# A change to a kernel

A Trainium2 kernel in raw Bass. Each change is traced through the code before it is run; then its result is given, and at the end why.

## The inputs

From the reference program:

~~~python
kernel_name = 'mk_xattn_seq_d1_seqx_r4_2f63df'
_drawn_inputs = setup_inputs
def setup_inputs(seed: int=0):
    np.random.seed(seed)
    _w = jnp.asarray
    def _rec_inputs():
        import jax
        import jax.numpy as jnp
        _rk = jax.random.key(seed)
        x = -0.0003929 + 0.9999 * jax.random.normal(jax.random.fold_in(_rk, 1), (8, 512, 256), jnp.float32)
        _lenS = 512 - jax.random.randint(jax.random.fold_in(_rk, 7), (8,), 0, max(1, 512 // 4) + 1, jnp.int32)
        _lenS2 = 512 - jax.random.randint(jax.random.fold_in(_rk, 8), (8,), 0, max(1, 512 // 4) + 1, jnp.int32)
        _ctx_1024P = jax.random.normal(jax.random.fold_in(_rk, 11), (8, 16, 256), jnp.float32)
        _ctx_1024c = jax.random.dirichlet(jax.random.fold_in(_rk, 511), 0.3 * jnp.ones((16,), jnp.float32), (8, 512))
        _ctx_1024t = jnp.einsum('bsk,bkd->bsd', _ctx_1024c, _ctx_1024P)
        _ctx_1024t = _ctx_1024t * jax.lax.rsqrt(jnp.mean(jnp.square(_ctx_1024t)) + 1e-12) * 0.953939
        ctx_1024 = 0.000227908 + 0.99994 * (_ctx_1024t + 0.3 * jax.random.normal(jax.random.fold_in(_rk, 611), (8, 512, 256), jnp.float32))
        itok_BxS_0_255 = jax.random.randint(jax.random.fold_in(_rk, 12), (8, 512), 0, 64, jnp.int32)
        return (x, ctx_1024, itok_BxS_0_255)
    x, ctx_1024, itok_BxS_0_255 = _rec_inputs()
    def _L0_xattn_setup():
        import jax, jax.numpy as jnp
        import numpy as np
        import math
        EPS_RMS = 1.1920929e-07
        EPS_DEN = 1e-06
        def rmsnorm(x, gamma):
            ms = jnp.mean(x * x, axis=-1, keepdims=True)
            return x * jax.lax.rsqrt(ms + EPS_RMS) * gamma
        key = jax.random.key(seed)
        ks = jax.random.split(key, 8)
        B, T, K, D = (4, 1024, 64, 256)
        x_tokens = jax.random.normal(ks[0], (B, T, D), dtype=jnp.float32)
        ctx = jax.random.normal(ks[1], (B, K, D), dtype=jnp.float32)
        idx = jnp.sort(jax.random.randint(ks[2], (B, T), 0, K), axis=-1)
        s = 1.0 / math.sqrt(D)
        Wq = jax.random.normal(ks[3], (D, D), dtype=jnp.float32) * s
        Wk = jax.random.normal(ks[4], (D, D), dtype=jnp.float32) * s
        Wv = jax.random.normal(ks[5], (D, D), dtype=jnp.float32) * s
        Wo = jax.random.normal(ks[6], (D, D), dtype=jnp.float32) * s
        return {'x_tokens': x_tokens, 'ctx': ctx, 'ctx_index_per_token': idx, 'gamma_q': jnp.ones((D,), jnp.float32), 'gamma_kv': jnp.ones((D,), jnp.float32), 'Wq': Wq, 'Wk': Wk, 'Wv': Wv, 'Wo': Wo}
    _L0_xattn_all = _L0_xattn_setup()
    _L0_xattn_in = {k: v for k, v in _L0_xattn_all.items() if k in ('gamma_q', 'gamma_kv', 'Wq', 'Wk', 'Wv', 'Wo')}
    del _L0_xattn_all
    return {'x': x, 'ctx_1024': ctx_1024, 'itok_BxS_0_255': itok_BxS_0_255, 'L0_xattn_gamma_q': _L0_xattn_in['gamma_q'], 'L0_xattn_gamma_kv': _L0_xattn_in['gamma_kv'], 'L0_xattn_Wq': _L0_xattn_in['Wq'], 'L0_xattn_Wk': _L0_xattn_in['Wk'], 'L0_xattn_Wv': _L0_xattn_in['Wv'], 'L0_xattn_Wo': _L0_xattn_in['Wo']}
def setup_inputs(seed=0):
    import zlib
    import numpy as np
    out = dict(_drawn_inputs(seed))
    spreads = {'L0_xattn_gamma_q': (1.0, 0.2), 'L0_xattn_gamma_kv': (1.0, 0.2)}
    factors = {}
    for name, (base, spread) in spreads.items():
        noise = np.random.default_rng([zlib.crc32(name.encode()), seed]).standard_normal(out[name].shape)
        drawn = base * np.exp(spread * noise) if base else spread * noise
        out[name] = jnp.asarray(drawn.astype(out[name].dtype))
    for name, factor in factors.items():
        out[name] = (out[name] * factor).astype(out[name].dtype)
    return out
~~~

## The kernel

This version passes the check below. Parts that the changes do not touch are left out, as marked.

~~~python
from contextlib import ExitStack
import concourse.bass as bass
from concourse import mybir
F32 = mybir.dt.float32
F32R = mybir.dt.float32r
I32 = mybir.dt.int32
ALU = mybir.AluOpType
ACT = mybir.ActivationFunctionType
AX = mybir.AxisListType
B, S, D, H = 8, 512, 256, 16
HD = D // H
P = 128
KC = D // P
TPB = S // P
NT = B * TPB
NP = NT // 2
WIN = 3
BLK = 64
ROWS = BLK + WIN - 1
NBLK = S // BLK + 2
EPS_RMS = 1.1920929e-07
# ... lines 22 to 24 left out
AHEAD = 2
LAG = TPB
WARM = 5
PARTS = ((0, 0), (1, 0), (0, 1))
# ... lines 29 to 39 left out
    for sem, n in waits:
        eng.wait_ge(sem, n)
def over_batches(eng, body, alone=1):
    for b in range(alone):
        body(b)
    with eng.Fori(alone, B - AHEAD) as b:
# ... lines 46 to 54 stand in the diff
            return stack.enter_context(nc.sbuf_tensor(name, shape, dt))
        def pb(name, shape):
            return stack.enter_context(nc.psum_tensor(name, shape, F32))
        def sem(name):
            return stack.enter_context(nc.semaphore(name))
        wq_hl = sb("wq_hl", [P, 2, KC, D], F32R)
        wkv_hl = sb("wkv_hl", [P, 2, KC, 2 * D], F32R)
# ... lines 62 to 66 left out
        ones = sb("ones", [P, P])
# ... lines 68 to 87 left out
        spread_mv = sb("spread_mv", [P, S], F32R)
# ... lines 89 to 91 left out
        idx_bc = sb("idx_bc", [P, S], I32)
# ... lines 93 to 113 stand in the diff
        q_sb = sb("q_sb", [P, 2, 2 * D])
# ... lines 115 to 135 left out
        wq_raw = v_tile[:, TPB - 1, 0:KC * D].rearrange("p (k n) -> p k n", k=KC)
# ... lines 137 to 144 stand in the diff
        a_ps = pb("a_ps", [P, 512])
        o_ps = pb("o_ps", [P, 512])
        kv_ps = pb("kv_ps", [P, 512])
        k_win = k_ps[:, :, :].rearrange("p a b -> p (a b)")
        v_win = v_ps[:, :, :].rearrange("p a b -> p (a b)")
        first_keys = (a_ps[:, 0:D], o_ps[:, 0:D], kv_ps[:, 0:D])
        first_values = (v_ps[:, 0, 0:D], v_ps[:, 1, 0:D], a_ps[:, D:2 * D])
        shifted_ps = q_ps[:, 384:384 + WIN]
        last_banks = (a_ps, v_ps[:, 0, :])
# ... lines 154 to 160 stand in the diff
        wq_here = sem("wq_here")
# ... lines 162 to 176 left out
        ctx_first = sem("ctx_first")
        ctx_loaded = sem("ctx_loaded")
        ctx_var = sem("ctx_var")
        ctx_root = sem("ctx_root")
        rms_step = sem("rms_step")
        ctx_rms = sem("ctx_rms")
        cT_high = sem("cT_high")
        cT_split = sem("cT_split")
        kv_ready = sem("kv_ready")
        hi_ready = sem("hi_ready")
        lo_ready = sem("lo_ready")
        table_loaded = sem("table_loaded")
# ... lines 189 to 192 left out
        spread_zero = sem("spread_zero")
# ... lines 194 to 196 left out
        spread_done = sem("spread_done")
# ... lines 198 to 203 stand in the diff
        first_cT_high = sem("first_cT_high")
# ... lines 205 to 214 left out
        tile_k = sem("tile_k")
        tile_v = sem("tile_v")
        tile_prod = sem("tile_prod")
# ... lines 218 to 290 left out
        def _(sp):
# ... lines 292 to 309 left out
            def place_table(u, slot):
                dst = table[:, slot, :, :]
                for j in range(WIN):
                    sp.dma_start(dst[0:BLK, j, :].bitcast(F32), kv_hi[j:j + BLK, :].bitcast(F32)).then_inc(table_loaded, 16)
                sp.wait_ge(lo_ready, u + 1)
                for j in range(WIN):
                    sp.dma_start(dst[BLK:P, j, :].bitcast(F32), kv_lo[j:j + BLK, :].bitcast(F32)).then_inc(table_loaded, 16)
            def near():
# ... lines 318 to 320 left out
                                 x_sb[:, 2 * g:2 * g + 2, :]).then_inc(stored, 16)
# ... lines 322 to 332 stand in the diff
                    if g % 2 == 0 and g // 2 + 1 < B:
# ... lines 334 to 390 left out
        def _(pool):
# ... lines 392 to 398 left out
            for j in range(WIN):
                last = nc.gpsimd.affine_select(out=shift[:, j, :].rearrange("p (h r) -> p h r", h=2),
                                               in_=ones[:, :].rearrange("p (h r) -> p h r", h=2),
                                               compare_op=ALU.is_equal, fill=0.0, base=-j,
                                               pattern=[[0, 2], [-1, BLK]], channel_multiplier=1)
            last.then_inc(shift_ready, 1)
            def split_wo():
                pool.wait_ge(wo_here, 16)
                nc.gpsimd.tensor_copy(wo_hl[:, 0, :, :], wo_raw[:, :, :]).then_inc(wo_high, 1)
                pool.wait_ge(wo_high, 1)
# ... lines 409 to 419 stand in the diff
                                            xT[:, g % 2].rearrange("p s k t -> p (s k t)"),
                                            xT_hl[:, g % 2, 0].rearrange("p s k t -> p (s k t)").bitcast(F32),
                                            ALU.subtract).then_inc(cols_split, 1)
# ... lines 423 to 441 left out
                def weigh_last():
# ... lines 443 to 446 left out
                    nc.gpsimd.tensor_tensor(
                        wv[:, 1, 0:n].rearrange("p (a d) -> p a d", d=HD),
                        v_sb[:, 1, 0:n].rearrange("p (a d) -> p a d", d=HD),
                        w_sb[:, 1, 0:WIN * H].unsqueeze(2).to_broadcast([P, WIN * H, HD]),
                        ALU.mult).then_inc(last_wv[0], 1)
                def residual(g):
                    pool.wait_ge(pair_copied, g + 1)
# ... lines 454 to 460 stand in the diff
                    if g + 2 < NP:
# ... lines 462 to 503 left out
        def _(act):
            act.wait_ge(ones_ready, 1)
            nc.scalar.activation(c_root[0:1, 0:1], ones[0:1, 0:1], ACT.Sqrt)
# ... lines 507 to 515 stand in the diff
                nc.scalar.activation(wkv_hl[:, 0, k, :], wkv_raw[:, k, :], ACT.Copy,
                                     scale=gkv_sb[:, k:k + 1]).then_inc(wkv_high, 1)
            def wq_hi():
                act.wait_ge(wq_here, 16)
                for k in range(KC):
                    last = nc.scalar.activation(wq_hl[:, 0, k, :], wq_raw[:, k, :], ACT.Copy, scale=gq_sb[:, k:k + 1])
# ... lines 522 to 544 stand in the diff
                                         first_cT[:, :, j:j + BLK].unsqueeze(2).to_broadcast([P, KC, 2, BLK]),
                                         ACT.Copy).then_inc(first_cT_high, 1)
                def first_keys_high(j):
                    act.wait_ge(first_k_ready, j + 1)
                    act.wait_ge(first_rms_ready, 1)
                    nc.scalar.activation(table[:, 0, j, 0:D], first_keys[j], ACT.Copy,
                                         scale=first_rms[:, j:j + 1]).then_inc(first_k_high, 1)
                def first_values_high(j):
                    act.wait_ge(*((kv_ready, 1) if j == WIN - 1 else (first_v_ready, j + 1)))
                    nc.scalar.activation(table[:, 0, j, D:2 * D], first_values[j], ACT.Copy,
                                         scale=first_rms[:, j:j + 1]).then_inc(
# ... lines 556 to 568 left out
                def query_copy(g):
                    act.wait_ge(q_done, g + 1)
                    if g >= 2:
                        act.wait_ge(tile_prod, 2 * (g - 1))
                    nc.scalar.activation(q_sb[:, g % 2, :], q_ps[:, :], ACT.Copy).then_inc(pair_q, 1)
# ... lines 574 to 642 left out
                square_tokens(0, 1)
# ... lines 644 to 649 stand in the diff
                columns_high(3)
# ... lines 651 to 663 stand in the diff
                attention_high(0)
# ... lines 665 to 667 left out
                spread_columns(2)
# ... lines 669 to 674 stand in the diff
                        columns_high(g + 2)
# ... lines 676 to 684 left out
                    if g + 1 < NP:
                        query_copy(g + 1)
                    square_tokens(g, 1)
# ... lines 688 to 694 stand in the diff
                copy_out(NP - 3)
# ... lines 696 to 699 left out
            def other():
                def ctx_square(u, slot, loads):
                    act.wait_ge(ctx_loaded, loads)
                    if not is_first(u):
                        act.wait_ge(ctx_squared, u)
                    nc.scalar.activation(c_sq[:, :], c_rows[0:ROWS, slot, :], ACT.Square,
                                         accum_out=c_ss[:, slot:slot + 1]).then_inc(ctx_squared, 1)
                def ctx_high(u, slot):
                    if not is_first(u):
                        act.wait_ge(kv_ready, u)
                    nc.scalar.activation(cT_hl[:, 0, :, :].rearrange("p k r -> p (k r)"), cT[:, slot, :],
                                         ACT.Copy).then_inc(cT_high, 1)
                def kv_high(g, u, slot):
                    act.wait_ge(kv_ready, u + 1)
# ... lines 714 to 720 stand in the diff
                    nc.scalar.activation(xT_hl[:, i // 2, 0, i % 2], xT[:, i // 2, i % 2], ACT.Copy).then_inc(xT_high, 1)
                def attention_high(t, i, bank=a_ps):
                    act.wait_ge(aT_ready, t + 1)
                    nc.scalar.activation(aT_hl[:, 0, 0, i % 2].rearrange("p k t -> p (k t)"), bank[:, 0:D],
                                         ACT.Copy).then_inc(aT_high, 1)
# ... lines 726 to 778 left out
        def _(dve):
# ... lines 780 to 802 left out
            nc.vector.scalar_tensor_tensor(one_less[:, :], row_of[:, :], minus_row[:, :], ones[:, 0:1], ALU.mult,
                                           ALU.add).then_inc(spread_step, 1)
            dve.wait_ge(spread_step, 4)
            nc.vector.tensor_scalar(batch_is[:, :], batch_i32[:, :], 0.0, None, ALU.is_equal).then_inc(spread_step, 1)
            for u in range(2):
# ... lines 808 to 817 stand in the diff
                                               wkv_hl[:, 0, k, :].bitcast(F32), ALU.mult, ALU.subtract).then_inc(wkv_split, 1)
            def wq_low(k):
                dve.wait_ge(wq_high, 1)
                nc.vector.scalar_tensor_tensor(wq_hl[:, 1, k, :], wq_raw[:, k, :], gq_sb[:, k:k + 1],
                                               wq_hl[:, 0, k, :].bitcast(F32), ALU.mult, ALU.subtract).then_inc(wq_split, 1)
            def context_low(u, slot):
                dve.wait_ge(cT_high, u)
                nc.vector.tensor_tensor(cT_hl[:, 1, :, :].rearrange("p k r -> p (k r)"), cT[:, slot, :],
                                        cT_hl[:, 0, :, :].rearrange("p k r -> p (k r)").bitcast(F32),
# ... lines 827 to 834 stand in the diff
                    nc.vector.tensor_tensor(
                        first_hl[:, 1, j, :, :].rearrange("p k (h r) -> p k h r", h=2),
                        first_cT[:, :, j:j + BLK].unsqueeze(2).to_broadcast([P, KC, 2, BLK]),
                        first_hl[:, 0, j, :, :].rearrange("p k (h r) -> p k h r", h=2).bitcast(F32),
                        ALU.subtract).then_inc(first_cT_split, 1)
                def first_keys_low(j):
                    dve.wait_ge(first_k_high, j + 1)
                    nc.vector.scalar_tensor_tensor(
                        table[BLK:P, 0, j, 0:D], first_keys[j][BLK:P, :], first_rms[BLK:P, j:j + 1],
                        table[BLK:P, 0, j, 0:D].bitcast(F32), ALU.mult, ALU.subtract).then_inc(first_k_low, 1)
                def first_values_low(j):
                    dve.wait_ge(*((hi_ready, 1) if j == WIN - 1 else (first_v_high, j + 1)))
# ... lines 847 to 866 stand in the diff
                    nc.vector.tensor_reduce(den_ps, w_raw[:, :].rearrange("p (t j h) -> p t h j", t=2, j=WIN),
                                            AX.X, ALU.add).then_inc(summed, 1)
                def bound(g):
                    dve.wait_ge(summed, g + 1)
                    dve.wait_ge(x_squared, 2 * g + 2)
                    nc.vector.scalar_tensor_tensor(den_max[:, :, :], x_ss[:, g % 2, :].unsqueeze(2).to_broadcast([P, 2, H]),
                                                   DEN_LEAST, den_ps, ALU.add, ALU.max).then_inc(bounded, 1)
# ... lines 874 to 884 left out
                def product(g, s):
                    dve.wait_ge(pair_q, g + 1)
                    dve.wait_ge(tile_k, 2 * g + s + 1)
                    if g >= 1 and s == 0:
                        dve.wait_ge(scored, g)
                    nc.vector.tensor_tensor(
                        prod[:, s, :].rearrange("p (j d) -> p j d", j=WIN),
                        k_win[:, 0:WIN * D].rearrange("p (j d) -> p j d", j=WIN),
                        q_sb[:, g % 2, s * D:(s + 1) * D].unsqueeze(1).to_broadcast([P, WIN, D]),
                        ALU.mult).then_inc(tile_prod, 1)
# ... lines 895 to 924 left out
                def residual_prior():
                    rows = x_sb[:, NT - 4:NT - 2, :].rearrange("p i d -> p (i d)")
# ... lines 927 to 933 left out
                def spread_rows():
                    dve.wait_ge(spread_here, 32)
                    dve.wait_ge(spread_zero, 1)
                    nc.vector.scalar_tensor_tensor(spread_mv[0:B, :], spread_i32[0:B, :], 1.0, spread_i32[0:B, :],
                                                   ALU.mult, ALU.mult).then_inc(spread_ready, 1)
                    nc.vector.tensor_copy(spread_mv[32:32 + B, :], spread_i32[32:32 + B, :]).then_inc(spread_ready, 1)
                spread_rows()
                dve.wait_ge(squares_summed, 1)
# ... lines 942 to 948 stand in the diff
                for step in norms[1:]:
# ... lines 950 to 953 left out
                nc.vector.tensor_copy(first_rms[:, :], shifted_ps).then_inc(first_rms_ready, 1)
# ... lines 955 to 969 stand in the diff
                product(0, 1)
                first_values_low(1)
# ... lines 972 to 985 stand in the diff
                for step in norms[1:]:
                    step()
                attention_low(0)
                reduce(2)
# ... lines 990 to 995 stand in the diff
                    reduce(g)
                    u = made_in(g)
                    if u is not None:
                        context_step(u)
                product(NP - 1, 0)
                sums(NP - 2)
# ... lines 1002 to 1020 left out
                def ctx_norms(g, slots):
                    def guess():
                        dve.wait_ge(ctx_root, g + 1)
                        nc.vector.reciprocal(c_r0[:, slots], c_root[:, slots]).then_inc(rms_step, 1)
                    def its_square():
                        dve.wait_ge(rms_step, 4 * g + 1)
                        nc.vector.tensor_tensor(c_r0sq[:, slots], c_r0[:, slots], c_r0[:, slots], ALU.mult).then_inc(rms_step, 1)
                    def near_one():
                        dve.wait_ge(rms_step, 4 * g + 2)
                        nc.vector.tensor_tensor(c_vr[:, slots], c_r0sq[:, slots], c_var[:, slots], ALU.mult).then_inc(rms_step, 1)
                    def correction():
                        dve.wait_ge(rms_step, 4 * g + 3)
                        nc.vector.tensor_scalar(c_fix[:, slots], c_vr[:, slots], -0.5, 1.5, ALU.mult, ALU.add).then_inc(rms_step, 1)
                    def corrected():
                        dve.wait_ge(rms_step, 4 * g + 4)
                        nc.vector.tensor_tensor(c_rms[:, slots], c_r0[:, slots], c_fix[:, slots], ALU.mult).then_inc(ctx_rms, 1)
                    return guess, its_square, near_one, correction, corrected
# ... lines 1038 to 1134 left out
        def _(pe):
# ... lines 1136 to 1143 left out
            def project(to, columns, weights_hl, which=range(len(PARTS))):
                for n in which:
                    x, y = PARTS[n]
                    for k in range(KC):
                        last = nc.tensor.matmul(to, columns[:, x, k, :], weights_hl[:, y, k, :],
                                                start=(n == 0 and k == 0), stop=(n == len(PARTS) - 1 and k == KC - 1))
                return last
            def near():
                def sum_squares(first, end, group, bank, n):
                    pe.wait_ge(cT_squared, group + 1)
                    for u in range(first, end):
                        for k in range(KC):
# ... lines 1156 to 1161 stand in the diff
                        for k in range(KC):
                            last = nc.tensor.matmul(to, first_hl[:, x, j, k, :], wkv_hl[:, y, k, at:at + D],
                                                    start=(n == 0 and k == 0),
                                                    stop=(n == len(PARTS) - 1 and k == KC - 1))
                    return last
                def spread(b):
                    pe.wait_ge(spread_st_ready, b + 1)
# ... lines 1169 to 1183 stand in the diff
                        pe.wait_ge(pair_q, g)
                    if g >= 2:
                        pe.wait_ge(pair_w, g - 1)
                    for s in range(2):
                        last = project(q_ps[:, s * D:(s + 1) * D], xT_hl[:, g % 2, :, s], wq_hl)
                    last.then_inc(q_done, 1)
                def gather(b, i, to, at, done):
                    for j in range(WIN):
                        last = nc.tensor.matmul(to[:, j * D:(j + 1) * D], onehot_near[:, b % 2, i * P:(i + 1) * P],
                                                table[:, b, j, at:at + D], start=True, stop=True)
                    last.then_inc(done, 1)
                def keys(g, s):
                    t = 2 * g + s
                    b, i = t // TPB, t % TPB
                    if i == 0:
                        pe.wait_ge(onehot_made, b + 1)
# ... lines 1200 to 1206 stand in the diff
                def values(g, s):
                    t = 2 * g + s
                    if t > 0:
                        pe.wait_ge(tile_v_copied, t)
                    gather(t // TPB, t % TPB, v_win, D, tile_v)
                def transpose_tile(to, slot, s):
                    at = s * WIN * D
                    for k in range(KC):
                        for j in range(WIN):
                            last = nc.tensor.matmul(to[:, k * P:(k + 1) * P],
# ... lines 1217 to 1224 left out
                def transpose_sum(g):
                    pe.wait_ge(pair_wv, g + 1)
                    if g >= 1:
                        pe.wait_ge(pair_asplit, g)
                    for s in range(2):
                        last = transpose_tile(a_ps[:, s * D:(s + 1) * D], g % 2, s)
                    last.then_inc(pair_aT, 1)
# ... lines 1232 to 1249 left out
                for j in range(WIN):
                    last = nc.tensor.matmul(shifted_ps[:, j:j + 1], shift[0:ROWS, j, :], c_rms[:, 0:1], start=True, stop=True)
# ... lines 1252 to 1259 left out
                keys(0, 1)
                first_products(first_values[2], 2, D, [0, 1, 2]).then_inc(kv_ready, 1)
                kv_project(1)
                query(1)
# ... lines 1264 to 1284 stand in the diff
                    keys(g, 0)
                    values(g, 0)
                    transpose_sum(g - 2)
                    keys(g, 1)
                    values(g, 1)
                    if g % 2 == 1 and g // 2 + 1 < B:
                        spread(g // 2 + 1)
                    if g + 1 < NP:
                        query(g + 1)
                    u = made_in(g)
                    if u is not None:
# ... lines 1296 to 1302 stand in the diff
                project_out(NP - 3)
                for s in (1, 0):
                    pe.wait_ge(tile_prod, NT)
                    pe.wait_ge(last_wv[s], 1)
                    transpose_tile(k_ps[:, s, 0:D], 1, s).then_inc(last_aT[s], 1)
# ... lines 1308 to 1311 left out
            def other():
                def gather(i, to, at, done):
                    for j in range(WIN):
                        for c in range(NBLK):
                            last = nc.tensor.matmul(to[:, j * D:(j + 1) * D], onehot[:, c, :], table[:, c, j, at:at + D],
                                                    start=(c == 0), stop=(c == NBLK - 1))
                    last.then_inc(done, 1)
                def transpose_sum(t, i, to=a_ps):
                    if isinstance(t, int) and t == NT - 2:
                        pe.wait_ge(wv_here, 1)
                    elif isinstance(t, int) and t == NT - 1:
                        pe.wait_ge(wv_ready, NT - 1)
                    else:
                        pe.wait_ge(wv_ready, t + 1)
                    for k in range(KC):
                        for j in range(WIN):
                            last = nc.tensor.matmul(to[:, k * P:(k + 1) * P],
                                                    wv_tile[:, i % 2, j * D + k * P:j * D + (k + 1) * P],
                                                    ident[:, :], start=(j == 0), stop=(j == WIN - 1), is_transpose=True)
                    last.then_inc(aT_ready, 1)
# ... lines 1332 to 1404 left out
~~~

## The check

Each version is built for the chip and then run in the instruction-level simulator with its race detector on. The run must end, and the outputs must be finite and agree with the reference within bounds. A version can fail by a data race, a semaphore race, a deadlock, NaN or inf, wrong values, a read of memory that it has not written, or a refusal by the build. The simulator fills memory that was never written with NaN and refuses most reads of bytes that still belong to an earlier tile.

## Change 1, to the kernel above

~~~diff
--- before.py
+++ after.py
@@ -46,9 +46,10 @@
         body(b)
     for b in range(B - AHEAD, B):
         body(b)
+GROUPS = ((0,), (1,), (2, 3), (4, 5), (6, 7))
+EDGE = len(GROUPS)
 def made_in(g):
-    b = {0: 1, 2: 2, 3: 3}.get(g, g // 2 + 2 if g % 2 == 0 else None)
-    return b if b is not None and b < B else None
+    return {0: 1, 2: 2, 4: 3, 8: 4}.get(g)
 def window_attention(nc, x_rows, x_cols, ctx_rows, ctx_cols, idx_cols, idx_all, gammas, wq, wkv, wo, out):
     with ExitStack() as stack:
         def sb(name, shape, dt=F32):
@@ -93,21 +94,29 @@
         onehot = sb("onehot", [P, NBLK, P], F32R)
         onehot_near = onehot[:, 0:2 * TPB, :].rearrange("p (u i) t -> p u (i t)", u=2)
         cT = sb("cT", [P, NBLK, KC * ROWS])
-        cT_hl = sb("cT_hl", [P, 2, KC, ROWS], F32R)
+        cT_two = sb("cT_two", [P, 2, KC, P], F32R)
+        cT_hl = cT_two[:, :, :, :].rearrange("p x k r -> p (x k r)")[:, 0:2 * KC * ROWS].rearrange(
+            "p (x k r) -> p x k r", x=2, k=KC)
+        edge_hl = sb("edge_hl", [P, 2, KC, B], F32R)
         c_rows = sb("c_rows", [P, NBLK, D])
         c_sq = sb("c_sq", [ROWS, D])
         c_ss = sb("c_ss", [ROWS, NBLK])
-        c_var = sb("c_var", [ROWS, NBLK])
-        c_root = sb("c_root", [ROWS, NBLK])
-        c_r0 = sb("c_r0", [ROWS, NBLK])
+        c_var_all = sb("c_var_all", [P, NBLK])
+        c_var = c_var_all[0:ROWS, :]
+        c_root_all = sb("c_root_all", [P, NBLK])
+        c_root = c_root_all[0:ROWS, :]
+        c_r0_all = sb("c_r0_all", [P, NBLK])
+        c_r0 = c_r0_all[0:ROWS, :]
         c_r0sq = sb("c_r0sq", [ROWS, NBLK])
-        c_vr = sb("c_vr", [ROWS, NBLK])
+        c_vr_all = sb("c_vr_all", [P, NBLK])
+        c_vr = c_vr_all[0:ROWS, :]
         c_fix = sb("c_fix", [ROWS, NBLK])
-        c_rms = sb("c_rms", [ROWS, NBLK])
+        c_rms_all = sb("c_rms_all", [P, NBLK])
+        c_rms = c_rms_all[0:ROWS, :]
         shift = sb("shift", [P, WIN, P])
         first_rms = sb("first_rms", [P, WIN])
-        kv_hi = sb("kv_hi", [ROWS, 2 * D], F32R)
-        kv_lo = sb("kv_lo", [ROWS, 2 * D], F32R)
+        kv_hi = sb("kv_hi", [P, 2 * D], F32R)
+        kv_lo = sb("kv_lo", [P, 2 * D], F32R)
         table = sb("table", [P, NBLK, WIN, 2 * D], F32R)
         x_sq = sb("x_sq", [P, D])
         x_ss = sb("x_ss", [P, 2, 2])
@@ -137,8 +146,11 @@
         wkv_raw = o_sb[:, :, :].rearrange("p t d -> p (t d)").rearrange("p (k n) -> p k n", k=KC)
         first_hl = table[:, B, :, :].rearrange("p j n -> p (j n)").rearrange("p (x j k m) -> p x j k m", x=2, j=WIN, k=KC)
         first_cT = cT[:, 0, :].rearrange("p (k r) -> p k r", k=KC)
-        cT_sq = c_rows[:, :, :].rearrange("p u d -> p (u d)")[:, 0:B * KC * ROWS].rearrange(
-            "p (u k r) -> p u k r", u=B, k=KC)
+        sq_mem = c_rows[:, :, :].rearrange("p u d -> p (u d)")
+        SQ_ONE, SQ_TWO, SQ_EDGE = AHEAD * KC * ROWS, (B - AHEAD) // 2 * KC * P, KC * P
+        cT_sq = sq_mem[:, 0:SQ_ONE].rearrange("p (u k r) -> p u k r", u=AHEAD, k=KC)
+        two_sq = sq_mem[:, SQ_ONE:SQ_ONE + SQ_TWO].rearrange("p (n k r) -> p n k r", k=KC, r=P)
+        edge_sq = sq_mem[:, SQ_ONE + SQ_TWO:SQ_ONE + SQ_TWO + SQ_EDGE].rearrange("p (k r) -> p k r", k=KC)
         k_ps = pb("k_ps", [P, 2, 512])
         v_ps = pb("v_ps", [P, 2, 512])
         q_ps = pb("q_ps", [P, 512])
@@ -154,7 +166,19 @@
         rect_ps = q_ps[:, 0:2 * WIN * H]
         den_ps = q_ps[:, 128:128 + 2 * H].rearrange("p (t h) -> p t h", t=2)
         inv_ps = q_ps[:, 192:192 + 2 * H].rearrange("p (t h) -> p t h", t=2)
-        norm_ps = [bank[0:ROWS, at:at + 2 * B].rearrange("r (n u) -> r n u", n=2) for bank, at in ((q_ps, 256), (o_ps, 256))]
+        def spare_rows(n):
+            at = SQ_ONE + SQ_TWO + SQ_EDGE + n * 2 * D
+            return sq_mem[0:B, at:at + 2 * D].bitcast(F32R)
+        edge_hi, edge_lo = spare_rows(0), spare_rows(1)
+        def two_contexts(n):
+            b = GROUPS[n][0]
+            return cT[:, b:b + 2, :].rearrange("p h (k r) -> p h k r", k=KC)[:, :, :, 1:1 + BLK]
+        def two_columns(a):
+            return a.rearrange("p k (h r) -> p h k r", h=2)
+        edge_columns = cT[:, 0:B, :].rearrange("p u (k r) -> p k u r", k=KC)[:, :, :, ROWS - 1]
+        norm_ps = [bank[0:rows, at:at + 2 * B].rearrange("r (n u) -> r n u", n=2)
+                   for bank, rows, at in ((q_ps, ROWS, 256), (o_ps, P, 256))]
+        edge_ps = (k_ps[0:B, 1, D:2 * D], v_ps[0:B, 1, D:2 * D])
         idx_here = sem("idx_here")
         wkv_here = [sem(f"wkv_here{k}") for k in range(KC)]
         gamma_here = sem("gamma_here")
@@ -198,6 +222,14 @@
         onehot_made = sem("onehot_made")
         cT_squared = sem("cT_squared")
         squares_summed = sem("squares_summed")
+        table_here = [sem(f"table_here{b}") for b in range(1, B)]
+        rows_zeroed = sem("rows_zeroed")
+        edge_high = sem("edge_high")
+        edge_split = sem("edge_split")
+        edge_done = sem("edge_done")
+        edge_hi_ready = sem("edge_hi_ready")
+        edge_lo_ready = sem("edge_lo_ready")
+        edge_here = sem("edge_here")
         shift_ready = sem("shift_ready")
         shifted = sem("shifted")
         first_rms_ready = sem("first_rms_ready")
@@ -322,11 +354,39 @@
                 for g in range(2):
                     sp.wait_ge(cols_split, g + 1)
                     load_columns(g + 2)
+                def place_rows(b, n, src, half, here):
+                    at = BLK * (b % 2) if n > 1 else 0
+                    for j in range(WIN):
+                        if n == 1:
+                            to, frm = slice(half, half + BLK), slice(j, j + BLK)
+                        else:
+                            first, end = (1, BLK) if j == 0 else (0, BLK) if j == 1 else (0, BLK - 1)
+                            to, frm = slice(half + first, half + end), slice(at + first + j - 1, at + end + j - 1)
+                        sp.dma_start(table[to, b, j, :].bitcast(F32), src[frm, :].bitcast(F32)).then_inc(here, 16)
+                def place_batch(b, n):
+                    here = table_here[b - 1]
+                    sp.wait_ge(hi_ready, n + 1)
+                    place_rows(b, n, kv_hi, 0, here)
+                    sp.wait_ge(lo_ready, n + 1)
+                    place_rows(b, n, kv_lo, BLK, here)
+                def zero_rows():
+                    sp.wait_ge(spread_zero, 1)
+                    for half in (0, BLK):
+                        sp.dma_start(table[half:half + 1, 2:B, 0, :].bitcast(F32),
+                                     spread_mv[B:2 * B - 2, :].bitcast(F32)).then_inc(rows_zeroed, 16)
+                def place_edges():
+                    for ready, src, half in ((edge_hi_ready, edge_hi, 0), (edge_lo_ready, edge_lo, BLK)):
+                        sp.wait_ge(ready, 2)
+                        sp.dma_start(table[half + BLK - 1:half + BLK, 2:B, WIN - 1, :].bitcast(F32),
+                                     src[2:B, :].bitcast(F32)).then_inc(edge_here, 16)
+                zero_rows()
                 for g in range(NP):
-                    u = {0: 1, 1: None}[g] if g < 2 else made_in(g - 1)
-                    if u is not None:
-                        sp.wait_ge(hi_ready, u + 1)
-                        place_table(u, u)
+                    n = {0: 1, 1: None}[g] if g < 2 else made_in(g - 1)
+                    if n is not None:
+                        for b in GROUPS[n]:
+                            place_batch(b, n)
+                            if b == 2:
+                                place_edges()
                     if g + 4 < NP:
                         sp.wait_ge(cols_split, g + 3)
                         load_columns(g + 4)
@@ -409,11 +469,16 @@
                 nc.gpsimd.tensor_tensor(wo_hl[:, 1, :, :], wo_raw[:, :, :], wo_hl[:, 0, :, :].bitcast(F32),
                                         ALU.subtract).then_inc(wo_split, 1)
             def near():
-                def square_context(first, end, loaded):
-                    pool.wait_ge(loaded, 16)
-                    nc.gpsimd.tensor_tensor(cT_sq[:, first:end, :, :].rearrange("p u k r -> p (u k r)"),
-                                            cT[:, first:end, :].rearrange("p u n -> p (u n)"),
-                                            cT[:, first:end, :].rearrange("p u n -> p (u n)"), ALU.mult).then_inc(cT_squared, 1)
+                def square_contexts():
+                    pool.wait_ge(ctx_first, 16)
+                    pool.wait_ge(ctx_loaded, 16)
+                    for n in range(AHEAD, EDGE):
+                        last = nc.gpsimd.tensor_tensor(two_columns(two_sq[:, n - AHEAD]), two_contexts(n), two_contexts(n),
+                                                       ALU.mult)
+                    last.then_inc(cT_squared, 1)
+                    edges = edge_columns.unsqueeze(2).to_broadcast([P, KC, P // B, B])
+                    nc.gpsimd.tensor_tensor(edge_sq[:, :, :].rearrange("p k (n u) -> p k n u", u=B), edges, edges,
+                                            ALU.mult).then_inc(cT_squared, 1)
                 def columns_low(g):
                     pool.wait_ge(cols_high, g + 1)
                     nc.gpsimd.tensor_tensor(xT_hl[:, g % 2, 1].rearrange("p s k t -> p (s k t)"),
@@ -454,7 +519,7 @@
                     rows = x_sb[:, 2 * g:2 * g + 2, :].rearrange("p i d -> p (i d)")
                     nc.gpsimd.tensor_tensor(rows, o_sb[:, g % 2, :], rows, ALU.add).then_inc(pair_res, 1)
                 columns_low(0)
-                square_context(AHEAD, B, ctx_loaded)
+                square_contexts()
                 columns_low(1)
                 split_wo()
                 for g in range(NP):
@@ -507,9 +572,9 @@
             act.dma_start(wkv_raw[:, 0, :], wkv[:, 0, :]).then_inc(wkv_here[0], 16)
             for n in range(2):
                 act.dma_start(spread_i32[32 * n:32 * n + B, :], idx_cols).then_inc(spread_here, 16)
-            def ctx_sqrt(g, slots):
+            def ctx_sqrt(g, slots, rows=ROWS):
                 act.wait_ge(ctx_var, g + 1)
-                nc.scalar.activation(c_root[:, slots], c_var[:, slots], ACT.Sqrt).then_inc(ctx_root, 1)
+                nc.scalar.activation(c_root_all[0:rows, slots], c_var_all[0:rows, slots], ACT.Sqrt).then_inc(ctx_root, 1)
             def wkv_hi(k):
                 act.wait_ge(wkv_here[k], 16)
                 act.wait_ge(gamma_here, 16)
@@ -522,23 +587,36 @@
                 last.then_inc(wq_high, 1)
             def near():
                 def context_high(u):
-                    if u == AHEAD:
+                    if u == 1:
+                        nc.scalar.activation(cT_hl[:, 0, :, :].rearrange("p k r -> p (k r)"), cT[:, u, :],
+                                             ACT.Copy).then_inc(cT_high, 1)
+                        return
+                    if u == 2:
                         act.wait_ge(ctx_loaded, 16)
-                    if u >= 2:
-                        act.wait_ge(kv_ready, u)
-                    nc.scalar.activation(cT_hl[:, 0, :, :].rearrange("p k r -> p (k r)"), cT[:, u, :],
-                                         ACT.Copy).then_inc(cT_high, 1)
-                def context_root_square(g, slots):
+                    act.wait_ge(kv_ready, u)
+                    nc.scalar.activation(two_columns(cT_two[:, 0]), two_contexts(u), ACT.Copy).then_inc(cT_high, 1)
+                def edge_columns_high():
+                    act.wait_ge(ctx_first, 16)
+                    act.wait_ge(ctx_loaded, 16)
+                    nc.scalar.activation(edge_hl[:, 0, :, :], edge_columns, ACT.Copy).then_inc(edge_high, 1)
+                def edge_rows_high(n):
+                    act.wait_ge(edge_done, 1)
+                    act.wait_ge(ctx_rms, 2)
+                    nc.scalar.activation(edge_hi[:, n * D:(n + 1) * D], edge_ps[n], ACT.Copy,
+                                         scale=c_rms_all[0:B, EDGE:EDGE + 1]).then_inc(edge_hi_ready, 1)
+                def context_root_square(g, slots, rows=ROWS):
                     act.wait_ge(rms_step, 4 * g + 1)
-                    nc.scalar.activation(norm_ps[g][:, 0, 0:slots.stop - slots.start], c_r0[:, slots],
+                    nc.scalar.activation(norm_ps[g][:, 0, 0:slots.stop - slots.start], c_r0_all[0:rows, slots],
                                          ACT.Square).then_inc(rms_step, 1)
                 def kv_high(u):
                     act.wait_ge(kv_ready, u + 1)
                     act.wait_ge(ctx_rms, 1 if u < AHEAD else 2)
                     if u >= 2:
-                        act.wait_ge(table_loaded, (u - 1) * 32 * WIN)
-                    nc.scalar.activation(kv_hi[:, :], kv_ps[0:ROWS, :], ACT.Copy,
-                                         scale=c_rms[:, u:u + 1]).then_inc(hi_ready, 1)
+                        for b in GROUPS[u - 1]:
+                            act.wait_ge(table_here[b - 1], 32 * WIN)
+                    rows = ROWS if u == 1 else P
+                    nc.scalar.activation(kv_hi[0:rows, :], kv_ps[0:rows, :], ACT.Copy,
+                                         scale=c_rms_all[0:rows, u:u + 1]).then_inc(hi_ready, 1)
                 def first_columns_high(j):
                     act.wait_ge(ctx_first, 16)
                     nc.scalar.activation(first_hl[:, 0, j, :, :].rearrange("p k (h r) -> p k h r", h=2),
@@ -644,6 +722,7 @@
                 kv_high(1)
                 spread_columns(1)
                 context_high(2)
+                edge_columns_high()
                 query_copy(1)
                 rectify(0)
                 values_copy(0, 0)
@@ -651,13 +730,13 @@
                 make_onehot(1)
                 values_copy(0, 1)
                 square_tokens(1, 0)
+                ctx_sqrt(1, slice(AHEAD, EDGE + 1), P)
+                query_copy(2)
                 values_copy(1, 0)
-                ctx_sqrt(1, slice(AHEAD, B))
                 square_tokens(1, 1)
-                query_copy(2)
                 rectify(1)
+                context_root_square(1, slice(AHEAD, EDGE + 1), P)
                 values_copy(1, 1)
-                context_root_square(1, slice(AHEAD, B))
                 columns_high(4)
                 values_copy(2, 0)
                 square_tokens(2, 0)
@@ -669,6 +748,8 @@
                 query_copy(3)
                 square_tokens(2, 1)
                 rectify(2)
+                edge_rows_high(0)
+                edge_rows_high(1)
                 for g in range(3, NP):
                     copy_out(g - 3)
                     if g + 2 < NP:
@@ -688,7 +769,7 @@
                     u = made_in(g)
                     if u is not None:
                         kv_high(u)
-                        if u + 1 < B:
+                        if u + 1 < len(GROUPS):
                             context_high(u + 1)
                     rectify(g)
                 attention_high(NP - 2, kv_ps)
@@ -714,7 +795,7 @@
                     act.wait_ge(ctx_rms, g + 1)
                     if not is_first(u):
                         act.wait_ge(table_loaded, u * 32 * WIN)
-                    nc.scalar.activation(kv_hi[:, :], kv_ps[0:ROWS, :], ACT.Copy,
+                    nc.scalar.activation(kv_hi[0:ROWS, :], kv_ps[0:ROWS, :], ACT.Copy,
                                          scale=c_rms[:, slot:slot + 1]).then_inc(hi_ready, 1)
                 def columns_high(t, i, loads):
                     act.wait_ge(xT_loaded[i // 2], loads)
@@ -808,10 +889,10 @@
                 last = nc.vector.tensor_scalar(spread_row[:, u * BLK:(u + 1) * BLK], col_i32[:, :], slope[:, :],
                                                offset[:, :], ALU.mult, ALU.add)
             last.then_inc(spread_step, 1)
-            def ctx_variance(g, slots, sums):
+            def ctx_variance(g, slots, sums, rows=ROWS):
                 if not is_first(g):
                     dve.wait_ge(ctx_rms, g)
-                nc.vector.tensor_scalar(c_var[:, slots], sums, 1.0 / D, EPS_RMS, ALU.mult, ALU.add).then_inc(ctx_var, 1)
+                nc.vector.tensor_scalar(c_var_all[0:rows, slots], sums, 1.0 / D, EPS_RMS, ALU.mult, ALU.add).then_inc(ctx_var, 1)
             def wkv_low(k):
                 dve.wait_ge(wkv_high, k + 1)
                 nc.vector.scalar_tensor_tensor(wkv_hl[:, 1, k, :], wkv_raw[:, k, :], gkv_sb[:, k:k + 1],
@@ -827,8 +908,8 @@
                                         ALU.subtract).then_inc(cT_split, 1)
             def kv_low(u, slot):
                 dve.wait_ge(hi_ready, u + 1)
-                nc.vector.scalar_tensor_tensor(kv_lo[:, :], kv_ps[0:ROWS, :], c_rms[:, :].unsqueeze(2)[:, slot, :],
-                                               kv_hi[:, :].bitcast(F32), ALU.mult, ALU.subtract).then_inc(lo_ready, 1)
+                nc.vector.scalar_tensor_tensor(kv_lo[0:ROWS, :], kv_ps[0:ROWS, :], c_rms[:, :].unsqueeze(2)[:, slot, :],
+                                               kv_hi[0:ROWS, :].bitcast(F32), ALU.mult, ALU.subtract).then_inc(lo_ready, 1)
             def near():
                 def first_columns_low(j):
                     dve.wait_ge(first_cT_high, j + 1)
@@ -847,20 +928,37 @@
                     return nc.vector.scalar_tensor_tensor(
                         table[BLK:P, 0, j, D:2 * D], first_values[j][BLK:P, :], first_rms[BLK:P, j:j + 1],
                         table[BLK:P, 0, j, D:2 * D].bitcast(F32), ALU.mult, ALU.subtract)
-                def ctx_norms(g, slots):
+                def two_low(n):
+                    dve.wait_ge(cT_high, n)
+                    nc.vector.tensor_tensor(two_columns(cT_two[:, 1]), two_contexts(n),
+                                            two_columns(cT_two[:, 0].bitcast(F32)), ALU.subtract).then_inc(cT_split, 1)
+                def rows_low(n):
+                    dve.wait_ge(hi_ready, n + 1)
+                    nc.vector.scalar_tensor_tensor(kv_lo[:, :], kv_ps[:, :], c_rms_all[:, n:n + 1], kv_hi[:, :].bitcast(F32),
+                                                   ALU.mult, ALU.subtract).then_inc(lo_ready, 1)
+                def edge_columns_low():
+                    dve.wait_ge(edge_high, 1)
+                    nc.vector.tensor_tensor(edge_hl[:, 1, :, :], edge_columns, edge_hl[:, 0, :, :].bitcast(F32),
+                                            ALU.subtract).then_inc(edge_split, 1)
+                def edge_rows_low(n):
+                    dve.wait_ge(edge_hi_ready, n + 1)
+                    nc.vector.scalar_tensor_tensor(edge_lo[:, n * D:(n + 1) * D], edge_ps[n], c_rms_all[0:B, EDGE:EDGE + 1],
+                                                   edge_hi[:, n * D:(n + 1) * D].bitcast(F32),
+                                                   ALU.mult, ALU.subtract).then_inc(edge_lo_ready, 1)
+                def ctx_norms(g, slots, rows):
                     square_of, fix = (norm_ps[g][:, n, 0:slots.stop - slots.start] for n in range(2))
                     def guess():
                         dve.wait_ge(ctx_root, g + 1)
-                        nc.vector.reciprocal(c_r0[:, slots], c_root[:, slots]).then_inc(rms_step, 1)
+                        nc.vector.reciprocal(c_r0_all[0:rows, slots], c_root_all[0:rows, slots]).then_inc(rms_step, 1)
                     def near_one():
                         dve.wait_ge(rms_step, 4 * g + 2)
-                        nc.vector.tensor_tensor(c_vr[:, slots], square_of, c_var[:, slots], ALU.mult).then_inc(rms_step, 1)
+                        nc.vector.tensor_tensor(c_vr_all[0:rows, slots], square_of, c_var_all[0:rows, slots], ALU.mult).then_inc(rms_step, 1)
                     def correction():
                         dve.wait_ge(rms_step, 4 * g + 3)
-                        nc.vector.tensor_scalar(fix, c_vr[:, slots], -0.5, 1.5, ALU.mult, ALU.add).then_inc(rms_step, 1)
+                        nc.vector.tensor_scalar(fix, c_vr_all[0:rows, slots], -0.5, 1.5, ALU.mult, ALU.add).then_inc(rms_step, 1)
                     def corrected():
                         dve.wait_ge(rms_step, 4 * g + 4)
-                        nc.vector.tensor_tensor(c_rms[:, slots], c_r0[:, slots], fix, ALU.mult).then_inc(ctx_rms, 1)
+                        nc.vector.tensor_tensor(c_rms_all[0:rows, slots], c_r0_all[0:rows, slots], fix, ALU.mult).then_inc(ctx_rms, 1)
                     return guess, near_one, correction, corrected
                 def sums(g):
                     dve.wait_ge(squared, g + 1)
@@ -942,7 +1040,7 @@
                 ctx_variance(0, slice(0, AHEAD), k_win[0:ROWS, 0:AHEAD])
                 for j in range(WIN):
                     first_columns_low(j)
-                norms = ctx_norms(0, slice(0, AHEAD))
+                norms = ctx_norms(0, slice(0, AHEAD), ROWS)
                 wkv_low(0)
                 norms[0]()
                 wkv_low(1)
@@ -955,15 +1053,15 @@
                 for j in range(WIN):
                     first_keys_low(j)
                 def context_step(u):
-                    kv_low(u, u)
-                    if u + 1 < B:
-                        context_low(u + 1, u + 1)
+                    rows_low(u)
+                    if u + 1 < len(GROUPS):
+                        two_low(u + 1)
                 def weights(g):
                     sums(g)
                     bound(g)
                     invert(g)
                     normalize(g)
-                norms = ctx_norms(1, slice(AHEAD, B))
+                norms = ctx_norms(1, slice(AHEAD, EDGE + 1), P)
                 product(0, 0)
                 first_values_low(0)
                 context_low(1, 1)
@@ -972,14 +1070,15 @@
                 first_values_low(2).then_inc(lo_ready, 1)
                 reduce(0)
                 kv_low(1, 1)
+                two_low(2)
+                edge_columns_low()
                 product(1, 0)
                 weights(0)
                 product(1, 1)
                 dve.wait_ge(squares_summed, 2)
-                ctx_variance(1, slice(AHEAD, B), o_ps[0:ROWS, AHEAD:B])
+                ctx_variance(1, slice(AHEAD, EDGE + 1), o_ps[:, AHEAD:EDGE + 1], P)
                 reduce(1)
                 norms[0]()
-                context_low(2, 2)
                 product(2, 0)
                 weights(1)
                 product(2, 1)
@@ -990,6 +1089,9 @@
                 context_step(2)
                 for g in range(3, NP - 1):
                     product(g, 0)
+                    if g == 3:
+                        edge_rows_low(0)
+                        edge_rows_low(1)
                     weights(g - 1)
                     product(g, 1)
                     attention_low(g - 2)
@@ -1156,6 +1258,22 @@
                             last = nc.tensor.matmul(bank[0:ROWS, u * n:(u + 1) * n], cT_sq[:, u, k, :], ones[:, 0:n],
                                                     start=(k == 0), stop=(k == KC - 1))
                     last.then_inc(squares_summed, 1)
+                def sum_group_squares():
+                    pe.wait_ge(cT_squared, 3)
+                    for n in range(AHEAD, EDGE + 1):
+                        for k in range(KC):
+                            cols = edge_sq[:, k, :] if n == EDGE else two_sq[:, n - AHEAD, k, :]
+                            last = nc.tensor.matmul(o_ps[:, n:n + 1], cols, ones[:, 0:1], start=(k == 0), stop=(k == KC - 1))
+                    last.then_inc(squares_summed, 1)
+                def edge_project():
+                    pe.wait_ge(edge_split, 1)
+                    for to, at in zip(edge_ps, (0, D)):
+                        for n in range(len(PARTS)):
+                            x, y = PARTS[n]
+                            for k in range(KC):
+                                last = nc.tensor.matmul(to, edge_hl[:, x, k, :], wkv_hl[:, y, k, at:at + D],
+                                                        start=(n == 0 and k == 0), stop=(n == len(PARTS) - 1 and k == KC - 1))
+                    last.then_inc(edge_done, 1)
                 def first_products(to, j, at, which):
                     for n in which:
                         x, y = PARTS[n]
@@ -1169,15 +1287,18 @@
                     if b == 0:
                         pe.wait_ge(spread_ready, 2)
                     else:
-                        pe.wait_ge(lo_ready, b + 1 if b <= 2 else min(b + 2, B))
+                        pe.wait_ge(lo_ready, (2, 3, 4, 4, 5, 5, 5)[b - 1])
                     bank = k_ps[:, 1, :] if b == 0 else kv_ps[:, :]
                     nc.tensor.matmul(bank, spread_st[:, b % 2, :], spread_mv[:, :], start=True, stop=True).then_inc(spread_done, 1)
                 def kv_project(u):
                     pe.wait_ge(cT_split, u)
-                    if u >= 2:
+                    if u == 1:
+                        last = project(kv_ps[0:ROWS, :], cT_hl, wkv_hl)
+                    else:
                         pe.wait_ge(lo_ready, u)
-                        pe.wait_ge(onehot_made, u if u <= 3 else u - 1)
-                    project(kv_ps[0:ROWS, :], cT_hl, wkv_hl).then_inc(kv_ready, 1)
+                        pe.wait_ge(onehot_made, {2: 2, 3: 3, 4: 5}[u])
+                        last = project(kv_ps[:, :], cT_two, wkv_hl)
+                    last.then_inc(kv_ready, 1)
                 def query(g):
                     pe.wait_ge(cols_split, g + 1)
                     if g >= 1:
@@ -1200,7 +1321,10 @@
                         if b == 0:
                             pe.wait_ge(first_k_low, WIN)
                         else:
-                            pe.wait_ge(table_loaded, 32 * WIN * b)
+                            pe.wait_ge(table_here[b - 1], 32 * WIN)
+                        if b == 2:
+                            pe.wait_ge(rows_zeroed, 32)
+                            pe.wait_ge(edge_here, 32)
                     if t > 0:
                         pe.wait_ge(tile_prod, t)
                     gather(b, i, k_win, 0, tile_k)
@@ -1264,21 +1388,22 @@
                 keys(1, 0)
                 pe.wait_ge(lo_ready, 1)
                 values(0, 0)
-                sum_squares(AHEAD, B, 1, o_ps, 1)
+                sum_group_squares()
                 spread(1)
                 values(0, 1)
                 keys(1, 1)
+                query(2)
                 values(1, 0)
-                query(2)
-                values(1, 1)
                 pe.wait_ge(ident_ready, 1)
                 keys(2, 0)
                 kv_project(2)
+                values(1, 1)
                 keys(2, 1)
                 values(2, 0)
                 transpose_sum(0)
                 values(2, 1)
                 query(3)
+                edge_project()
                 pe.wait_ge(wo_split, 1)
                 project_out(0)
                 for g in range(3, NP):
@@ -1296,7 +1421,7 @@
                         kv_project(u)
                     if g < NP - 1:
                         project_out(g - 2)
-                pe.wait_ge(lo_ready, B)
+                pe.wait_ge(lo_ready, len(GROUPS))
                 pe.wait_ge(onehot_made, B)
                 keep_warm(5, kv_ps)
                 transpose_prior()
~~~

### Trace

1. The hunks, in order.
   - `GROUPS`, `EDGE`=5 and `made_in` = {0:1, 2:2, 4:3, 8:4}.
   - `cT_two` aliases `cT_hl`. `edge_hl` is new. The norm buffers and `kv_hi`/`kv_lo` grow to 128 rows.
   - `sq_mem` views in `c_rows`, `edge_hi`/`edge_lo`, a 128-row `norm_ps[1]` in `o_ps`, and `edge_ps` in the upper halves of `k_ps` bank 1 and `v_ps` bank 1.
   - New semaphores `table_here[b]`, `rows_zeroed` and `edge_*`.
   - SP: `place_batch`, `zero_rows`, `place_edges`.
   - Pool: `square_contexts`.
   - ACT: two-batch `context_high`, edge activations, a moved `query_copy(2)`.
   - DVE: `two_low`, `rows_low`, edge lows.
   - PE: `sum_group_squares`, `edge_project`, new wait counts, moved `query(2)` and `values(1, 1)`.

2. Do the carved views fit in `c_rows`? NBLK = 10, so a row has 2560 words. SQ_ONE = 2·2·66 = 264, SQ_TWO = 3·2·128 = 768 and SQ_EDGE = 256, together 1288. The two spare rows take 512 each and end at 2312. They fit without overlap.

3. Are the table rows right? `two_contexts` takes columns 1..64, so kv row at+r is window position r+1. Table row r of tap j needs position r+j, which is kv row at+r+j-1.
   - j=0 copies rows 1..63 from at+0..at+62.
   - j=1 copies 64 rows.
   - j=2 copies rows 0..62 from at+1..at+63.
   - Row 0 of tap 0 comes from `zero_rows`: spread_mv partitions 8..13, six rows of 512, into batches 2..7, after `spread_zero`. The visible DVE writes touch partitions 0..7 and 32..39 only.
   - Row 63 of tap 2 comes from column `ROWS - 1` = 65 through `edge_hi[2:B]`.
   Coverage is complete. The column-0 padding stands in omitted lines.

4. Do the DMA counts match? `place_rows` issues three DMAs of 16 per half, so 96 = `32 * WIN` per batch, each batch on its own semaphore. `edge_here` and `rows_zeroed` each receive 2·16 = 32. The Trainium skill's DMA page says only the full count means landed data, and every wait is for the full count. `kv_high(3)` waits for `table_here[1]` and `[2]` before overwriting `kv_hi`. `rows_low` follows through `hi_ready`.

5. Does `kv_ps` alternate safely between `spread` and `kv_project`?
   - `spread(1)` needs lo_ready 2, and `kv_project(2)` needs onehot_made 2.
   - `spread(2)` at g=3 needs lo_ready 3, and `kv_project(3)` at g=4 needs onehot_made 3.
   - `spread(3)` at g=5 and `spread(4)` at g=7 need lo_ready 4, and `kv_project(4)` at g=8 needs onehot_made 5.
   - `spread(5)`, `spread(6)` and `spread(7)` need lo_ready 5, the final total.
   Each wait names the last reader of the bank.

6. Can the reordered start deadlock? `ctx_sqrt(1)` needs `ctx_variance(1)`, which follows `product(1, 1)`. That needs `keys(1, 1)`, issued before `query(2)`. `query(2)` needs pair_q 2 and pair_w 1, and `weights(0)` precedes `product(1, 1)` on DVE. `query_copy(2)` then needs q_done 3, and `values(1, 0)` follows it on PE. At SP g=3, `place_edges` waits for DVE's edge lows after `product(3, 0)`, and columns through 6 are already queued. No cycle appears in the printed lines.

7. Are the edge norms right? `edge_sq` repeats the eight edges 16 times, so row r of `o_ps` column 5 holds batch r%8. Rows 0..7 of `c_rms_all[:, EDGE]` are therefore the right scales. Columns 2..5 are the four summed, and cT_squared 3 covers both Pool increments. The engine that squares group 0 is not printed, so its order against Pool rests on hidden lines.

8. Who else uses the banks of `edge_ps`? `k_win[:, 0:768]` spans `k_ps` bank 0 and columns 0..255 of bank 1. `edge_ps[0]` is columns 256..511 of that bank 1, rows 0..7. The bytes are disjoint, but bank and quadrant 0 are shared. The Trainium skill's PSUM page says two different engines in one bank and quadrant at once collide even at disjoint columns, reads included.

9. Is the write of `edge_project` ordered after the previous bank readers? Its only wait is `pe.wait_ge(edge_split, 1)`. `keys(2, 1)` precedes it, and `product(2, 1)` reads `k_ps` bank 1 with tile_prod 6 as its signal. `query(3)` waits for cols_split, pair_q 3 and pair_w 2. The last comes from `weights(1)`, which DVE issues before `product(2, 1)`. The intervening `values(2, 1)` and `transpose_sum(0)` waits do not name tile_prod 6 either. `values_copy(2, 1)`, reading `v_ps` bank 1, is likewise unnamed before the second projection. PE order and `query(3)`'s length give time, but no semaphore closes this.

10. Are the edge readers ordered before PE reuses the bank? ACT's `edge_rows_high(0)` waits for `edge_done` and ctx_rms 2. PE proceeds through `project_out(0)` to `keys(3, 0)`, which waits for tile_prod 6 and not for `edge_hi_ready`. On DVE, `product(3, 0)` increments tile_prod to 7, then `edge_rows_low(0)` reads `edge_ps[0]`. `keys(3, 1)` waits for exactly tile_prod 7, so PE's tap-2 write into bank 1 is released as that read begins. `edge_rows_low(1)` has the same exposure in `v_ps` bank 1 against the values matmuls, with no PE wait on `edge_lo_ready`. ACT's edge reads may also coincide with DVE's read in `product(3, 0)`.

11. Does the older code depend on such sharing? In the printed lines, sharers of `kv_ps`, `q_ps` and `a_ps` are chained by whole-bank waits (lo_ready/onehot_made, pair_q/pair_w, pair_asplit). The edge reads are new unordered neighbours.

12. Weighing: data placement, counts and liveness close. The strongest fault is step 10, released by one shared tile_prod value, with step 9 ahead of it in program order. The forecast is a PSUM bank conflict between PE and a VectorE or ScalarE access. The doubt is that the bytes are disjoint. The `[1,6,512]` against `[6,512]` DMA shapes are a smaller build risk.

Verdict before the run: it fails with a data race (chance of passing: 39 in 100).

### Result

The version failed with a data race.

~~~text
PsumBankConflict: PSUM bank conflict (core 0): PE WRITE(k_ps) and the earlier DVE READ(k_ps) both use PSUM bank 1, partitions 0-31, and nothing orders them: the earlier instruction is DVE instruction #61 and engine PE is only synchronized with DVE instructions through #60.
Prior Instruction I-2627 : DVE TensorTensor wait:S[tile_k]>=6 out=[dt.float32@prod_set+768:[[1536, 128], [1, 768]]] in=[dt.float32@k_ps_set:[[1024, 128], [1, 768]], dt.float32@q_sb_set+256:[[1024, 128], [0, 3], [1, 256]]] op=AluOpType.mult  update:S[tile_prod]++1
Current Instruction I-3873 :  PE Matmult wait:S[edge_split]>=1 out=[dt.float32@k_ps_set+768:[[1024, 8], [1, 256]]] in=[dt.float32r@wkv_hl_set:[[2048, 128], [1, 256]], dt.float32r@edge_hl_set:[[32, 128], [1, 8]]] start_tensor_calc=True stop_tensor_calc=False tile_size=(128, 32) tile_position=(0, 0) 
~~~

## Trying a fix

Step 9 found it: `PE WRITE(k_ps)` under `edge_split` is the first matmul of `edge_project`; DVE #61, waiting for `tile_k` 6, is `product(2, 1)`. PE needs `tile_prod` 6, likewise `tile_v_copied` 6. Step 10's readers need `edge_lo_ready` 2 before `keys(3, 0)`.

~~~diff
--- before.py
+++ after.py
@@ -1088,9 +1088,8 @@
                 reduce(2)
                 context_step(2)
+                edge_rows_low(0)
+                edge_rows_low(1)
                 for g in range(3, NP - 1):
                     product(g, 0)
-                    if g == 3:
-                        edge_rows_low(0)
-                        edge_rows_low(1)
                     weights(g - 1)
                     product(g, 1)
@@ -1268,4 +1267,6 @@
                 def edge_project():
                     pe.wait_ge(edge_split, 1)
+                    pe.wait_ge(tile_prod, 6)
+                    pe.wait_ge(tile_v_copied, 6)
                     for to, at in zip(edge_ps, (0, D)):
                         for n in range(len(PARTS)):
@@ -1407,4 +1408,5 @@
                 pe.wait_ge(wo_split, 1)
                 project_out(0)
+                pe.wait_ge(edge_lo_ready, 2)
                 for g in range(3, NP):
                     keys(g, 0)
~~~

Both banks are now free before `edge_project` writes them, and both edge readers finish before PE gathers again, because each low waits for its high. Moving the lows ahead of `product(3, 0)` avoids a cycle with the new PE wait. The remaining risk is a deadlock if the left-out `values_copy(2, 1)` stands later than expected on ACT, or a second fault in the later groups; the printed counts there agree, so passing is likelier. Chance of passing: 77 in 100.

The patched version passed the check.

The run confirms that the build accepts the patch and that all new waits end; the patched version was not run on a chip. The patch cures the fault. It gives up some overlap: `keys(3, 0)` now starts only after both edge lows, and the `tile_v_copied` wait also holds the first projection, which writes only `k_ps`. The reader-side wait and the moved lows were not tested alone. The forecast's place for `values_copy(2, 1)` was a guess at left-out lines.

## Why change 1 failed

The rule: semaphores, directly or through a chain, must order any two accesses of different engines to the same PSUM bank and quadrant; here, the TensorE write after the last VectorE or ScalarE read, and a later TensorE write after the new readers. It comes from the message and from the Trainium skill's PSUM page, by which such accesses at the same time raise `PSUM_COLLISION` even at disjoint columns.

Before the change, in the printed lines of this stretch, PE next wrote bank 1 of `k_ps` in `keys(3, 0)`, whose own `tile_prod` wait covered `product(2, 1)`; in the same way the `tile_v_copied` wait of `values(3, 0)` covered `values_copy(2, 1)`. `edge_project` slipped in ahead of both.

A chip would be harmed whenever the two accesses overlap; how often they do is not run.

The trace in hindsight. Step 9 decided it, with the missing `tile_prod` 6. Step 12 ranks step 10 as "The strongest fault", but the message reports step 9's pair.

Step 5 is false in "Each wait names the last reader of the bank": `spread(3)` and `spread(4)` both wait for `lo_ready` 4, so that wait at `spread(4)` cannot name a read that follows `spread(3)`. The printed `keys(6, 0)` supplies the order, since it waits for `onehot_made` 4 before `spread(4)` at g=7. `spread(6)` and `spread(7)` rest in the same way on `keys(10, 0)` and `keys(12, 0)`.

Step 10's exposure was never reported by a run; the patched version closes it with `edge_lo_ready` and the moved lows. The result settles step 12's build risk: the build accepted the DMA shapes. Steps 3 and 7 rested partly on left-out lines.

To carry over. When a change places a new matmul output in spare columns of a PSUM bank, check that semaphores order the PE's write against every other engine's reads and writes of that bank and quadrant, even where the bytes are disjoint, and that they order the new readers against later PE writes and against the other engines' accesses there.
